# A change to a kernel

A Trainium2 kernel in raw Bass. Each change is traced through the code before it is run; then its result is given, and at the end why.

## The inputs

The reference program's inputs, by name, type and shape:

~~~text
x: float32 [16, 256, 256]
ctx_1024: float32 [16, 256, 256]
g_xattn: float32 [1]
g_ffn: float32 [1]
L0_xattn_w_q: float32 [256, 256]
L0_xattn_b_q: float32 [256]
L0_xattn_w_k: float32 [256, 256]
L0_xattn_b_k: float32 [256]
L0_xattn_w_v: float32 [256, 256]
L0_xattn_b_v: float32 [256]
L0_xattn_w_o: float32 [256, 256]
L0_xattn_b_o: float32 [256]
L0_ffn_conf_w: float32 [8, 256]
L0_ffn_conf_b: float32 [8]
L0_ffn_gate_w: float32 [8, 1024, 256]
L0_ffn_up_w: float32 [8, 1024, 256]
L0_ffn_down_w: float32 [8, 256, 1024]
L0_ffn_wealth: float32 [8]
~~~

## The kernel

This version passes the check below. Parts that the changes do not touch are left out, as marked.

~~~python
import concourse.bass as bass
from concourse import mybir
from contextlib import ExitStack
BATCHES, SEQ, D = 16, 256, 256
HEADS, DK = 16, 16
EXPERTS, INNER = 8, 1024
P = 128
TOKENS = BATCHES * SEQ
HC = D // P
QT = SEQ // P
SLOT = 32
GROUPS = HEADS * SLOT // P
HPG = P // SLOT
STACK = 64
HPP = P // STACK
HPAIRS = HEADS // HPP
# ... lines 17 to 20 left out
ROW = 272
COMB = D
TOKCOL = D + EXPERTS
NCONST = 19
BLOCKS = P // DK // HPP
UNIT = HPAIRS + 4
# ... lines 27 to 33 left out
i32 = mybir.dt.int32
# ... lines 35 to 37 left out
def build_program(nc, x, ctxT, wq, wk, wv, wo, bq, bk, bv, bo, confT, conf_b, wealth, g_attn, g_ffn,
                  gate_T, up_T, down_T, ident, tri, expert_row, expert_no, token_no, ones_at, pick_rows, pad_rows, out):
    disp = nc.dram_tensor("dispatched", [EXPERTS * REGION, ROW], fp32, kind="Internal").ap()
    acc = nc.dram_tensor("accumulated", [TOKENS + P, D], fp32, kind="Internal").ap()
    with ExitStack() as keep:
        def sb(stack, name, shape, dt=fp32):
            return stack.enter_context(nc.sbuf_tensor(name, shape, dt))
        def sem(name):
            return keep.enter_context(nc.semaphore(name))
        stage = sb(keep, "stage", [P, WCOLS])
        idn = sb(keep, "idn", [P, P])
        counts = sb(keep, "counts", [P, EXPERTS], i32)
        tiles = sb(keep, "tiles", [P, EXPERTS], i32)
# ... lines 51 to 54 left out
        def load_third(eng, e, n):
            of = (gate_T, up_T, down_T)[n][e].rearrange("(c p) n -> p c n", p=P)
            eng.dma_start(stage[:, n * third:(n + 1) * third].rearrange("p (c n) -> p c n", c=of.shape[1]),
                          of).then_inc(s_stage[n], 16)
        def high_third(eng, e, n, hi):
            eng.wait_ge(s_stage[n], 16 * (e + 1))
            part = slice(n * third, (n + 1) * third)
            nc.scalar.activation(hi[:, part], stage[:, part], ACT.Copy).then_inc(s_hi, 1)
        def rest_third(eng, e, n, hi, lo):
            eng.wait_ge(s_hi, 3 * e + n + 1)
            part = slice(n * third, (n + 1) * third)
            eng.tensor_tensor(lo[:, part], stage[:, part], hi[:, part].bitcast(fp32), ALU.subtract).then_inc(s_split, 1)
# ... lines 67 to 71 left out
class Alone:
    def __init__(self, eng, name, seen):
        self.eng, self.seen, self.register = eng, seen, eng.alloc_register(name)
    def wait_ge(self, semaphore, value):
        if not isinstance(value, int):
            self.eng.reg_mov(self.register, value)
            value = self.register
        self.eng.wait_ge(*self.seen)
        self.eng.wait_ge(semaphore, value)
def attention_stage(nc, sb_in, sem, load_third, disp, acc, x, ctxT, wq, wk, wv, wo,
                    bq, bk, bv, bo, confT, conf_b, wealth, g_attn, g_ffn, ident, tri,
                    expert_row, expert_no, token_no, ones_at, pick_rows, pad_rows, idn, counts, tiles):
    with ExitStack() as own:
        def sb(name, shape, dt=fp32):
            return sb_in(own, name, shape, dt)
        x_all = sb("x_all", [P, BATCHES, QT, D])
        cT = [sb(f"ctxT{i}", [P, HC, SEQ]) for i in range(2)]
        wq_s = sb("wq_s", [P, HC, D])
        wk_s = sb("wk_s", [P, HC, D])
        wv_s = sb("wv_s", [P, HC, D])
        wo_s = sb("wo_s", [P, HC, D])
        bq_s = sb("bq_s", [P, HC])
        bk_s = sb("bk_s", [P, HC])
        bv_s = sb("bv_s", [P, D])
        bo_s = sb("bo_s", [P, D])
        conf_s = sb("conf_s", [P, HC, EXPERTS])
        cb_s = sb("cb_s", [P, QT, EXPERTS])
        wealth_s = sb("wealth_s", [P, QT, EXPERTS])
        eoff = sb("eoff", [P, QT, EXPERTS])
# ... lines 101 to 107 stand in the diff
        minus_half = sb("minus_half", [P, QT])
        stats = sb("stats", [P, QT, 6])
        mv = sb("mv", [P, QT, 2])
# ... lines 111 to 115 left out
        shift2 = sb("shift2", [P, QT])
        xn = sb("xn", [P, QT, D])
# ... lines 118 to 121 left out
        q = [sb(f"queries{i}", [P, HPAIRS, SEQ], f32r) for i in range(2)]
        k = [sb(f"keys{i}", [P, HPAIRS, SEQ], f32r) for i in range(2)]
        picks = {what: sb(f"picks_{what}", [P, BLOCKS, P], f32r) for what in ("Q high", "Q rest", "K high", "K rest")}
# ... lines 125 to 127 left out
        v = [sb(f"values{i}", [P, QT, HEADS, SLOT]) for i in range(2)]
        probs = [sb(f"probs{i}", [P, HPG, QT, SEQ]) for i in range(2)]
        oS = sb("oS", [P, GROUPS, SEQ])
# ... lines 131 to 137 stand in the diff
        bids = sb("bids", [P, QT, EXPERTS])
        t8 = sb("t8", [P, QT, EXPERTS])
        u8 = sb("u8", [P, QT, EXPERTS])
# ... lines 141 to 148 stand in the diff
        dv = sb("dv", [P, QT])
        ed = sb("ed", [P, QT])
        w1 = sb("w1", [P, QT])
        c8 = sb("c8", [P, QT, EXPERTS])
        w2 = sb("w2", [P, QT])
        posf = sb("posf", [P, 2, QT])
        posi = sb("posi", [P, 2, QT], i32)
# ... lines 156 to 158 left out
        misc = own.enter_context(nc.psum_tensor("misc", [P, 2, 256], fp32))
        names = """x_loaded ctx_loaded consts_loaded pads_loaded pads_stored consts_made constants_ready
            misc_written misc_read ln_stats ln_chain ln_scaled ln_done ln2_chain ln2_stats ln2_scaled
            ln2_done bias_added q_split k_split high_chain unit_written unit_read picks_loaded shifted max_scored max_taken pv_done pv_read
            sums_inverted x2_stored sigmoid_half_ready route_chain masks_ready second_ready
# ... lines 164 to 171 stand in the diff
            def free(self, eng, what):
                n = self.before + self.order.index(what)
                if not (isinstance(n, int) and n == 0):
                    eng.wait_ge(s["misc_read"], n)
            def after(self, what):
                return self.before + (self.order.index(what) + 1)
            def written(self, eng, what):
                eng.wait_ge(s["misc_written"], self.after(what))
            def read(self, eng, what):
                eng.wait_ge(s["misc_read"], self.after(what))
        def first_unit(b):
            last = isinstance(b, int) and b == BATCHES - 1
            return b * UNIT + 8 if not last else b * UNIT + 4
        def after_all(use):
            return use.before + len(use.order)
# ... lines 187 to 207 stand in the diff
            return isinstance(b, int) and b == 0
        def chain(eng, name, each, b):
            n = [0]
            def link(instruction):
                n[0] += 1
                assert n[0] <= each
                instruction.then_inc(s[name], 1)
                eng.wait_ge(s[name], b * each + n[0])
# ... lines 216 to 218 left out
        def _(sp):
            def load_x(b):
                sp.dma_start(x_all[:, b], x[b].rearrange("(t p) d -> p t d", p=P)).then_inc(s["x_loaded"], 16)
            load_x(0)
            sp.dma_start(probs[0][:], pick_rows).then_inc(s["picks_loaded"], 16)
            sp.dma_start(cT[0][:], ctxT[0].rearrange("(c p) s -> p c s", p=P)).then_inc(s["ctx_loaded"], 16)
            consts = ((idn[:], ident), (wq_s[:], wq.rearrange("(c p) n -> p c n", p=P)), (bq_s[:], bq),
# ... lines 226 to 231 left out
                      (tri_s[:], tri), (tok[:], token_no), (ones_row[:], ones_at))
            assert len(consts) == NCONST
            for to, of in consts:
                sp.dma_start(to, of).then_inc(s["consts_loaded"], 16)
            sp.dma_start(pads[:], pad_rows).then_inc(s["pads_loaded"], 16)
            def load_ctx(b, par):
                sp.wait_ge(s["ctx_loaded"], b * 16)
                sp.dma_start(cT[par][:], ctxT[bass.ds(b, 1)].rearrange("o (c p) s -> p (o c) s", p=P)).then_inc(s["ctx_loaded"], 16)
            load_ctx(1, 1)
            sp.wait_ge(s["x_loaded"], 16)
            load_x(1)
            def store_shift(b, par, use):
                use.read(sp, "MT")
                for u in range(HPP):
                    row_ = u * STACK + SHIFT
                    sp.dma_start(q[par][row_:row_ + 1].bitcast(fp32), max_rows[u * HPAIRS:(u + 1) * HPAIRS].bitcast(fp32)).then_inc(s["shifted"], 16)
# ... lines 248 to 255 stand in the diff
            def store_residual(b, use):
# ... lines 257 to 266 stand in the diff
                    store_shift(b + 1, 1 - par, use)
            over_batches(sp, body)
            store_residual(BATCHES - 1, EPILOGUE)
            sp.wait_ge(s["counted"], 1)
            for e in range(EXPERTS):
                n = sp.value_load(counts[0:1, e:e + 1], min_val=0, max_val=TOKENS)
                sp.dma_start(disp[bass.ds(n + e * REGION, TILE)].rearrange("(t p) d -> p t d", p=P),
                             pads[:].unsqueeze(1).to_broadcast([P, TT, ROW])).then_inc(s["pads_stored"], 16)
            sp.wait_ge(s["x2_stored"], 16 * BATCHES)
            sp.wait_ge(s["pads_stored"], 16 + 16 * EXPERTS)
        @block.tensor
        def _(pe):
            mm = nc.tensor.matmul
            def turn(source, what, use):
                use.free(pe, what)
                for t in range(QT):
                    for c in range(HC):
                        last = nc.tensor.transpose(misc[:, c, t * P:(t + 1) * P], source[:, t, c * P:(c + 1) * P], idn[:])
                last.then_inc(s["misc_written"], 1)
            def turn_x(b, use):
                pe.wait_ge(s["ln_done"], b * QT + QT)
                turn(xn, "TX", use)
            def project(weights, source, what, use):
                use.free(pe, what)
                for o in range(HC):
                    for c in range(HC):
                        last = mm(misc[:, o, :], weights[:, c, o * P:(o + 1) * P], source[:, c, :], start=c == 0, stop=c == HC - 1)
                last.then_inc(s["misc_written"], 1)
            def project_q(use):
                use.read(pe, "TX")
                project(wq_s, xT, "Q", use)
            def project_k(b, par, use):
                pe.wait_ge(s["ctx_loaded"], b * 16 + 16)
                project(wk_s, cT[par], "K", use)
            def project_v(par, use):
                use.free(pe, "V")
                for t in range(QT):
                    for c in range(HC):
                        last = mm(misc[:, t, :], cT[par][:, c, t * P:(t + 1) * P], wv_s[:, c, :], start=c == 0, stop=c == HC - 1)
                last.then_inc(s["misc_written"], 1)
            def write_unit(n):
                if not (isinstance(n, int) and n < 2):
                    pe.wait_ge(s["unit_read"], n - 1)
            def stack(b, what, unit):
                for c in range(HC):
                    if c == 0:
                        pe.wait_ge(s["q_split" if what == "Q" else "k_split"], b + 1)
                    write_unit(unit + c)
                    for i in range(BLOCKS):
                        mm(scores[:, c, i, :], picks[what + " high"][:, i, :], high[what][:, c, :], start=True, stop=False)
                        last = mm(scores[:, c, i, :], picks[what + " rest"][:, i, :], rest[what][:, c, :], start=False, stop=True)
                    last.then_inc(s["unit_written"], 1)
            def max_scores(b, par, pair, units):
                if pair == 0:
                    pe.wait_ge(s["unit_read"], units)
                if not (is_first(b) and pair == 0):
                    pe.wait_ge(s["max_taken"], b * HPAIRS + pair)
                for t in range(QT):
                    for u in range(HPP):
                        r = slice(u * STACK, u * STACK + SHIFT)
                        last = mm(maxps[:, u, t, :], q[par][r, pair, t * P:(t + 1) * P], k[par][r, pair, :], start=True, stop=True)
                last.then_inc(s["max_scored"], 1)
            def turn_maxima(b, use):
                pe.wait_ge(s["max_taken"], b * HPAIRS + HPAIRS)
                use.free(pe, "MT")
                for t in range(QT):
                    last = nc.tensor.transpose(misc[0:HEADS, 0, t * P:(t + 1) * P], max_neg[:, t, :], idn[:])
                last.then_inc(s["misc_written"], 1)
            def score(b, par, pair):
                if pair == 0:
                    pe.wait_ge(s["shifted"], b * (16 * HPP) + 16 * HPP)
                write_unit(first_unit(b) + pair)
                for t in range(QT):
                    for u in range(HPP):
                        r = slice(u * STACK, (u + 1) * STACK)
                        last = mm(scores[:, pair % 2, u * QT + t, :], k[par][r, pair, t * P:(t + 1) * P], q[par][r, pair, :],
                                  start=True, stop=True)
                last.then_inc(s["unit_written"], 1)
            def weigh(b, par, g):
                pe.wait_ge(s["unit_read"], first_unit(b) + (2 * g + 2))
                if not (is_first(b) and g == 0):
                    pe.wait_ge(s["pv_read"], b * GROUPS + g)
                for t in range(QT):
                    for j in range(HPG):
                        last = mm(pv[j * SLOT:(j + 1) * SLOT, 0:SEQ], v[par][:, t, g * HPG + j, :], probs[g % 2][:, j, t, :],
                                  start=t == 0, stop=t == QT - 1)
                last.then_inc(s["pv_done"], 1)
            def turn_heads(b, t, use):
# ... lines 355 to 357 left out
                for g in range(GROUPS):
                    last = nc.tensor.transpose(misc[:, g // 2, (g % 2) * P:(g % 2 + 1) * P], oS[:, g, t * P:(t + 1) * P], idn[:])
                last.then_inc(s["misc_written"], 1)
            def turn_normed(use):
                use.read(pe, "TO1")
                turn(on, "TN", use)
            def attn_out(use):
                use.read(pe, "TN")
                use.free(pe, "WO")
                for t in range(QT):
# ... lines 368 to 376 stand in the diff
                for t in range(QT):
                    for c in range(HC):
                        last = mm(misc[:, t, 0:EXPERTS], x2T[:, c, t * P:(t + 1) * P], conf_s[:, c, :], start=c == 0, stop=c == HC - 1)
                last.then_inc(s["misc_written"], 1)
            def ranks(b, use):
# ... lines 382 to 388 stand in the diff
                last.then_inc(s["misc_written"], 1)
            pe.wait_ge(s["consts_loaded"], 16 * NCONST)
            pe.wait_ge(s["constants_ready"], 1)
            for b, use in ((0, PRO0), (1, PRO1)):
# ... lines 393 to 395 left out
                stack(b, "K", 4 * b)
                stack(b, "Q", 4 * b + 2)
            project_v(0, PRO2)
# ... lines 399 to 405 stand in the diff
                score(b, par, 0)
                if nxt:
                    project_v(1 - par, use)
                max_of_next(0)
                score(b, par, 1)
                if back:
                    turn_heads(b - 1, 0, use)
                max_of_next(1)
                if back:
                    turn_heads(b - 1, 1, use)
                score(b, par, 2)
                if back:
                    turn_normed(use)
                max_of_next(2)
                if ahead:
                    project_k(b + 2, par, use)
                score(b, par, 3)
                weigh(b, par, 0)
                if ahead:
# ... lines 425 to 430 stand in the diff
                score(b, par, 5)
                if ahead:
                    project_q(use)
                weigh(b, par, 1)
# ... lines 435 to 465 stand in the diff
        def _(act):
            def exps(b, pair):
                act.wait_ge(s["unit_written"], first_unit(b) + (pair + 1))
                g = pair // 2
                if not (is_first(b) and g < 2):
# ... lines 471 to 474 left out
            def read_stack(par, what, unit):
                to, bias = (q, 0.0) if what == "Q" else (k, ones_row[:, 0:1])
                for c in range(HC):
                    act.wait_ge(s["unit_written"], unit + (c + 1))
                    nc.scalar.activation(to[par][:, c * BLOCKS:(c + 1) * BLOCKS, :], scores[:, c], ACT.Identity,
                                         bias=bias).then_inc(s["unit_read"], 1)
            def norm_x(b):
                act.wait_ge(s["ln_scaled"], b + 1)
# ... lines 483 to 494 stand in the diff
                nc.scalar.activation(to, misc[:], ACT.Copy).then_inc(s["misc_read"], 1)
            def read_dense(b, what, bias, scale, use):
                use.written(act, what)
                if not is_first(b):
                    act.wait_ge(s["q_split" if what == "Q" else "k_split"], b)
                for c in range(HC):
                    last = nc.scalar.activation(dense[what][:, c, :], misc[:, c, :], ACT.Identity, bias=bias[:, c:c + 1], scale=scale)
                last.then_inc(s["misc_read"], 1)
            def read_q(b, use):
                read_dense(b, "Q", bqs, DK ** -0.5, use)
            def read_k(b, use):
                read_dense(b, "K", bk_s, 1.0, use)
# ... lines 507 to 509 left out
            def sigmoid(use):
                use.read(act, "LG")
                nc.scalar.activation(ez[:], z[:], ACT.Exp, scale=-1.0).then_inc(s["sigmoid_half_ready"], 1)
            def second_weight(b):
                act.wait_ge(s["masks_ready"], b + 1)
                nc.scalar.activation(ed[:], dv[:], ACT.Exp).then_inc(s["second_ready"], 1)
# ... lines 516 to 519 left out
            for b, use in ((0, PRO0), (1, PRO1)):
                read_k(b, use)
                norm_x(b)
                read_whole(xT[:], "TX", use)
# ... lines 524 to 530 stand in the diff
                if back:
                    read_whole(oT[:], "TN", use)
                if ahead:
                    read_k(b + 2, use)
                exps(b, 3)
                if ahead:
                    norm_x(b + 2)
                read_pv(b, 0)
# ... lines 539 to 567 stand in the diff
        @block.vector
        def _(dve):
            V = nc.vector
            alone = Alone(dve, "dve_awaited", (s["consts_made"], 2))
            both8 = [P, QT, EXPERTS]
            def spread(column):
                return column[:].unsqueeze(2).to_broadcast(both8)
            def stats_x(b):
                alone.wait_ge(s["x_loaded"], b * 16 + 16)
                if not is_first(b):
                    alone.wait_ge(s["ln_stats"], b)
                link = chain(alone, "ln_chain", QT, b)
                for t in range(QT):
                    link(V.bn_stats(stats[:, t, :], of_batch(b, t)))
                if not is_first(b):
                    alone.wait_ge(s["ln_done"], b * QT)
                for t in range(QT):
                    last = V.bn_aggr(mv[:, t, :], stats[:, t, :])
                last.then_inc(s["ln_stats"], 1)
            def norm_heads(b, t, use):
                use.written(dve, f"TO{t}")
                heads = misc[:].rearrange("p a (h c) -> p (a h) c", c=SLOT)
# ... lines 590 to 593 left out
            def residual(b, use):
                use.written(dve, "WO")
                dve.wait_ge(s["bias_added"], b + 1)
                if not is_first(b):
                    dve.wait_ge(s["ln2_done"], b * QT)
                xb = x_all[:, bass.ds(b, 1)].rearrange("p o t d -> p (o t d)")
                V.scalar_tensor_tensor(xb, misc[:].rearrange("p t d -> p (t d)"), tg[:, 0:1], xb,
                                       ALU.mult, ALU.add).then_inc(s["misc_read"], 1)
                use.read(alone, "WO")
                link = chain(alone, "ln2_chain", QT, b)
                for t in range(QT):
                    link(V.bn_stats(stats2[:, t, :], of_batch(b, t)))
# ... lines 606 to 608 left out
            def read_v(par, use):
                use.written(dve, "V")
                for t in range(QT):
                    last = V.tensor_tensor(v[par][:, t, :, 0:DK], misc[:, t, :].rearrange("p (h d) -> p h d", d=DK),
                                           bv_s[:].rearrange("p (h d) -> p h d", d=DK), ALU.add)
                last.then_inc(s["misc_read"], 1)
            def maxima(b, pair):
                dve.wait_ge(s["max_scored"], b * HPAIRS + (pair + 1))
                to = max_neg[:].rearrange("p t (u n) -> p u t n", u=HPP)[:, :, :, pair]
                V.tensor_reduce(to, maxps[:], AX.X, ALU.max, negate=True).then_inc(s["max_taken"], 1)
            def read_maxima(b, use):
                use.written(dve, "MT")
                if not is_first(b):
                    dve.wait_ge(s["shifted"], b * (16 * HPP))
                V.tensor_copy(max_rows[:], misc[0:HEADS, 0, :]).then_inc(s["misc_read"], 1)
            def read_logits(b, use):
                use.written(dve, "LG")
                V.tensor_tensor(z[:], misc[:, :, 0:EXPERTS], cb_s[:], ALU.add).then_inc(s["misc_read"], 1)
            def top_two(b):
                dve.wait_ge(s["sigmoid_half_ready"], b + 1)
                link = chain(dve, "route_chain", 14, b)
                link(V.tensor_scalar(t8[:], ez[:], 1.0, None, ALU.add))
                link(V.reciprocal(u8[:], t8[:]))
                link(V.tensor_tensor(bids[:], u8[:], wealth_s[:], ALU.mult))
                link(V.tensor_reduce(v1[:], bids[:], AX.X, ALU.max))
                link(V.tensor_tensor(t8[:], bids[:], spread(v1), ALU.is_equal))
                link(V.scalar_tensor_tensor(u8[:], t8[:], -float(EXPERTS), eno[:], ALU.mult, ALU.add))
                link(V.tensor_reduce(r1[:], u8[:], AX.X, ALU.min))
                link(V.tensor_tensor(m1[:], u8[:], spread(r1), ALU.is_equal))
                link(V.scalar_tensor_tensor(bids[:], m1[:], FAR, bids[:], ALU.mult, ALU.add))
                link(V.tensor_reduce(v2[:], bids[:], AX.X, ALU.max))
                V.tensor_tensor(dv[:], v2[:], v1[:], ALU.subtract)
                link(V.tensor_tensor(t8[:], bids[:], spread(v2), ALU.is_equal))
                link(V.scalar_tensor_tensor(u8[:], t8[:], -float(EXPERTS), eno[:], ALU.mult, ALU.add))
# ... lines 643 to 653 stand in the diff
                link(V.tensor_reduce(posf[:, 0, :], t8[:], AX.X, ALU.add))
                link(V.tensor_tensor(t8[:], m2[:], u8[:], ALU.mult))
                link(V.tensor_reduce(posf[:, 1, :], t8[:], AX.X, ALU.add))
                V.tensor_copy(posi[:], posf[:])
                dve.wait_ge(s["second_ready"], b + 1)
                link(V.tensor_scalar(w2[:], ed[:], 1.0, None, ALU.add))
                link(V.reciprocal(w1[:], w2[:]))
                link(V.tensor_scalar(w1[:], w1[:], tg[:, 1:2], None, ALU.mult))
# ... lines 662 to 670 stand in the diff
                for m, part in enumerate(("high", "rest")):
# ... lines 672 to 725 stand in the diff
            link(V.tensor_single_scalar(tiles[:], tiles[:], TILE.bit_length() - 1, ALU.arith_shift_right))
            V.tensor_scalar(tiles[:], tiles[:], 1, None, ALU.max).then_inc(s["counted"], 1)
            dve.wait_ge(s["counted"], 1)
        @block.gpsimd
        def _(pool):
            G = nc.gpsimd
            alone = Alone(pool, "pool_awaited", (s["consts_made"], 2))
            def scale_of(b, name, stats_ready, mv_, rstd_, shift_, done):
                alone.wait_ge(s[stats_ready], b + 1)
                link = chain(alone, name, 3, b)
                link(G.tensor_scalar(rstd_[:], mv_[:, :, 1], EPS, None, ALU.add))
# ... lines 737 to 741 left out
            def add_bias(b):
                pool.wait_ge(s["ln_done"], b * QT + QT)
                xb = x_all[:, bass.ds(b, 1)].rearrange("p o t d -> p (o t) d")
                G.tensor_tensor(xb, xb, bo_s[:].unsqueeze(1).to_broadcast([P, QT, D]), ALU.add).then_inc(s["bias_added"], 1)
            def split(b, what, use, units):
                alone.wait_ge(s["misc_read"], use.after(what))
                if not is_first(b):
                    alone.wait_ge(s["unit_written"], units)
                G.tensor_copy(high[what][:], dense[what][:]).then_inc(s["high_chain"], 1)
# ... lines 751 to 762 stand in the diff
            pool.wait_ge(s["consts_loaded"], 16 * NCONST)
            pool.wait_ge(s["consts_made"], 2)
            G.tensor_scalar(bo_s[:], bo_s[:], tg[:, 0:1], None, ALU.mult).then_inc(s["values_made"], 1)
            pool.wait_ge(s["values_made"], 1)
            for b, use in ((0, PRO0), (1, PRO1)):
                scale_x(b)
# ... lines 769 to 775 stand in the diff
                if back:
# ... lines 777 to 788 stand in the diff
        def sb(name, shape, dt=fp32):
            return sb_in(own, name, shape, dt)
        hi = [sb(f"w_hi{i}", [P, WCOLS], f32r) for i in range(2)]
        lo = [sb(f"w_lo{i}", [P, WCOLS], f32r) for i in range(2)]
        xg = sb("xg", [P, TT, ROW])
# ... lines 794 to 800 left out
        token = sb("token", [P, TT], i32)
        y = sb("y", [P, TT, D])
        noted_weight = sb("noted_weight", [P, TT])
        noted_token = sb("noted_token", [P, TT], i32)
# ... lines 805 to 828 left out
        def over_tiles(eng, name, tile, before_expert=None):
            n = eng.alloc_register(name)
            eng.reg_mov(n, 0)
            for e in range(EXPERTS):
                if before_expert:
                    before_expert(e)
                tile(e, 0, eng.snap(n), True)
                eng.reg_add(n, n, 1)
                count = eng.value_load(tiles[0:1, e:e + 1], min_val=1, max_val=TOKENS // TILE)
                with eng.If(count > 1):
                    with eng.Fori(1, count) as j:
                        tile(e, j, eng.snap(n), False)
                        eng.reg_add(n, n, 1)
            return eng.snap(n)
        block = own.enter_context(nc.Block())
        @block.sync
        def _(sp):
            def load_rows(first_row):
                sp.dma_start(xg[:], disp[bass.ds(first_row, TILE)].rearrange("(t p) d -> p t d", p=P)).then_inc(s_rows, 16)
            def tile(e, j, n, first):
                sp.wait_ge(s_noted, n)
                load_rows(j * TILE + e * REGION)
            total = over_tiles(sp, "sp_count", tile)
            sp.wait_ge(s_noted, total)
            load_rows(0)
            sp.wait_ge(s_all, 1)
            half = TOKENS // 2
            flat = out.rearrange("b s d -> (b s) d")
            sp.dma_start(flat[0:half], acc[0:half]).then_inc(s_out, 16)
            sp.wait_ge(s_out, 32)
        @block.tensor
        def _(pe):
            mm = nc.tensor.matmul
# ... lines 862 to 867 left out
            def gate_up(par, pair, n):
                pe.wait_ge(s_made, n * PAIRS + (pair + 1))
                for mat, bank in ((0, gate[pair % 2]), (1, up[pair % 2])):
                    for i in range(2):
                        cols = slice((2 * pair + i) * P, (2 * pair + i + 1) * P)
                        terms = [(w, r, c) for w, r in ((hi, x_hi), (hi, x_lo), (lo, x_hi)) for c in range(HC)]
                        for m, (w, r, c) in enumerate(terms):
                            last = mm(bank[:, i, :], weights(par, w, mat)[:, c, cols], r[:, c, :],
                                      start=m == 0, stop=m == len(terms) - 1)
                last.then_inc(s_pair, 1)
            def contract(par, pair, n):
# ... lines 879 to 881 left out
                for i in (2 * pair, 2 * pair + 1):
                    for t in range(TT):
                        for m, (r, w) in enumerate(((h_hi, hi), (h_lo, hi), (h_hi, lo))):
                            last = mm(down[t][:, 0:D], r[:, i, t * P:(t + 1) * P], weights(par, w, 2)[:, i, :],
# ... lines 886 to 924 left out
        def _(dve):
# ... lines 926 to 929 left out
            def tile(e, j, n, first):
                V.tensor_copy(noted_token[:], xg[:, :, TOKCOL].bitcast(i32))
                V.tensor_copy(noted_weight[:], xg[:, :, COMB + e]).then_inc(s_noted, 1)
# ... lines 933 to 947 left out
                for t in range(TT):
                    V.tensor_scalar(y[:, t, :], down[t][:, 0:D], weight[:, t:t + 1], None, ALU.mult).then_inc(s_y, 1)
# ... lines 950 to 955 left out
        def _(pool):
            pool.wait_ge(s_split, 1)
            alone = Alone(pool, "pool_awaited2", (s_split, 1))
            def tile(e, j, n, first):
                for t in range(TT):
                    pool.wait_ge(s_y, n * TT + (t + 1))
                    alone.wait_ge(s_added, n * (16 * TT) + 16 * t)
                    pool.indirect_dma_start(acc, bass.IndirectOffsetOnAxis(token[:, t:t + 1], axis=0),
                                            y[:, t, :], None, compute_op=ALU.add).then_inc(s_added, 16)
# ... lines 965 to 987 left out
    def on_partitions(row, repeat=1):
# ... lines 989 to 993 left out
        for part in range(2):
# ... lines 995 to 1037 left out
~~~

## The check

Each version is built for the chip and then run in the instruction-level simulator with its race detector on. The run must end, and the outputs must be finite and agree with the reference within bounds. A version can fail by a data race, a semaphore race, a deadlock, NaN or inf, wrong values, a read of memory that it has not written, or a refusal by the build. The simulator fills memory that was never written with NaN and refuses most reads of bytes that still belong to an earlier tile.

## Change 1, to the kernel above

~~~diff
--- before.py
+++ after.py
@@ -101,7 +101,8 @@
         eno = sb("eno", [P, QT, EXPERTS])
         tok = sb("tok", [P, BATCHES * QT], i32)
         tri_s = sb("tri_s", [P, P])
-        ones = sb("ones", [P, P])
+        before = sb("before", [P, P], f32r)
+        ones = sb("ones", [P, P], f32r)
         pads = sb("pads", [P, ROW])
         gates = sb("gates", [P, 2])
         tg = sb("tg", [P, 2])
@@ -131,7 +132,7 @@
         rsum = sb("rsum", [P, QT, HEADS])
         on = sb("on", [P, QT, D])
         oT = sb("oT", [P, HC, SEQ])
-        row = sb("row", [P, QT, ROW])
+        row = [sb(f"row{i}", [P, QT, ROW]) for i in range(2)]
         x2T = sb("x2T", [P, HC, SEQ])
         z = sb("z", [P, QT, EXPERTS])
         ez = sb("ez", [P, QT, EXPERTS])
@@ -141,8 +142,8 @@
         bqs = sb("bqs", [P, HC])
         m1 = sb("m1", [P, QT, EXPERTS])
         m2 = sb("m2", [P, QT, EXPERTS])
-        m12 = sb("m12", [P, QT, EXPERTS])
-        macc = sb("macc", [P, EXPERTS])
+        m12 = sb("m12", [P, QT, EXPERTS], f32r)
+        macc = sb("macc", [P, EXPERTS], f32r)
         v1 = sb("v1", [P, QT])
         v2 = sb("v2", [P, QT])
         r1 = sb("r1", [P, QT])
@@ -164,8 +165,9 @@
             rows_chain rows_ready scattered counts_summed count_chain counted values_made
             scale_chain scale2_chain""".split()
         s = {n: sem(n) for n in names}
-        AHEAD, NEXT, BACK = ["K", "TX", "Q"], ["V", "MT"], ["TO0", "TO1", "TN", "WO", "TX2", "LG", "RK"]
-        FULL = ["V", "TO0", "TO1", "TN", "K", "TX", "WO", "Q", "TX2", "LG", "MT", "RK"]
+        AHEAD, NEXT, LATE = ["K", "TX", "Q"], ["V", "MT"], ["RK"]
+        BACK = ["TO0", "TO1", "TN", "WO", "TX2", "LG"]
+        FULL = ["V", "TO0", "TO1", "TN", "K", "TX", "RK", "WO", "Q", "TX2", "MT", "LG"]
         class Use:
             def __init__(self, order, before):
                 self.order, self.before = order, before
@@ -187,21 +189,25 @@
         PRO0 = Use(AHEAD, 0)
         PRO1 = Use(AHEAD, after_all(PRO0))
         PRO2 = Use(NEXT, after_all(PRO1))
-        ITER0 = Use([n for n in FULL if n not in BACK], after_all(PRO2))
-        before1 = after_all(ITER0)
+        def without(*parts):
+            return [n for n in FULL if not any(n in part for part in parts)]
+        ITER0 = Use(without(BACK, LATE), after_all(PRO2))
+        ITER1 = Use(without(LATE), after_all(ITER0))
+        before2 = after_all(ITER1)
         def full_use(b):
-            return Use(FULL, b * len(FULL) + (before1 - len(FULL)))
-        ITER14 = Use([n for n in FULL if n not in AHEAD], after_all(full_use(BATCHES - 3)))
-        ITER15 = Use(BACK, after_all(ITER14))
-        EPILOGUE = Use(BACK, after_all(ITER15))
+            return Use(FULL, b * len(FULL) + (before2 - 2 * len(FULL)))
+        ITER14 = Use(without(AHEAD), after_all(full_use(BATCHES - 3)))
+        ITER15 = Use(without(AHEAD, NEXT), after_all(ITER14))
+        EPILOGUE = Use(without(AHEAD, NEXT), after_all(ITER15))
+        EPILOGUE2 = Use(LATE, after_all(EPILOGUE))
         def over_batches(eng, body):
-            body(0, 0, ITER0, True, True, False)
-            with eng.Fori(0, BATCHES // 2 - 2) as i:
-                for b, par in ((i * 2 + 1, 1), (i * 2 + 2, 0)):
-                    body(b, par, full_use(b), True, True, True)
-            body(BATCHES - 3, 1, full_use(BATCHES - 3), True, True, True)
-            body(BATCHES - 2, 0, ITER14, False, True, True)
-            body(BATCHES - 1, 1, ITER15, False, False, True)
+            body(0, 0, ITER0, True, True, False, False)
+            body(1, 1, ITER1, True, True, True, False)
+            with eng.Fori(1, BATCHES // 2 - 1) as i:
+                for b, par in ((i * 2, 0), (i * 2 + 1, 1)):
+                    body(b, par, full_use(b), True, True, True, True)
+            body(BATCHES - 2, 0, ITER14, False, True, True, True)
+            body(BATCHES - 1, 1, ITER15, False, False, True, True)
         def of_batch(b, t):
             return x_all[:, bass.ds(b, 1), t, :].rearrange("p o d -> p (o d)")
         def is_first(b):
@@ -248,8 +254,6 @@
             for b in range(2, BATCHES):
                 sp.wait_ge(s["x_loaded"], 16 * b)
                 load_x(b)
-            PRO2.read(sp, "V")
-            load_ctx(2, 0)
             store_shift(0, 0, PRO2)
             sp.wait_ge(s["pads_loaded"], 16)
             sp.dma_start(acc[TOKENS:], pads[:, 0:D]).then_inc(s["pads_stored"], 16)
@@ -257,10 +261,10 @@
                 use.read(sp, "WO")
                 sp.dma_start(acc[bass.ds(b * SEQ, SEQ)].rearrange("(t p) d -> p t d", p=P),
                              x_all[:, bass.ds(b, 1)].rearrange("p o t d -> p (o t) d")).then_inc(s["x2_stored"], 16)
-            def body(b, par, use, ahead, nxt, back):
-                if ahead and not (isinstance(b, int) and b + 3 >= BATCHES):
-                    use.read(sp, "V")
-                    load_ctx(b + 3, 1 - par)
+            def body(b, par, use, ahead, nxt, back, late):
+                if ahead:
+                    sp.wait_ge(s["misc_written"], use.before)
+                    load_ctx(b + 2, par)
                 if back:
                     store_residual(b - 1, use)
                 if nxt:
@@ -368,9 +372,9 @@
                     for c in range(HC):
                         last = mm(misc[:, t, :], oT[:, c, t * P:(t + 1) * P], wo_s[:, c, :], start=c == 0, stop=c == HC - 1)
                 last.then_inc(s["misc_written"], 1)
-            def turn_x2(b, use):
+            def turn_x2(b, par, use):
                 pe.wait_ge(s["ln2_done"], b * QT + QT)
-                turn(row, "TX2", use)
+                turn(row[par], "TX2", use)
             def logits(use):
                 use.read(pe, "TX2")
                 use.free(pe, "LG")
@@ -382,7 +386,7 @@
                 pe.wait_ge(s["masks_ready"], b + 1)
                 use.free(pe, "RK")
                 for t in range(QT):
-                    mm(misc[:, t, 0:EXPERTS], tri_s[:], m12[:, t, :], start=True, stop=False)
+                    mm(misc[:, t, 0:EXPERTS], before[:], m12[:, t, :], start=True, stop=False)
                     if t == 1:
                         mm(misc[:, t, 0:EXPERTS], ones[:], m12[:, 0, :], start=False, stop=False)
                     last = mm(misc[:, t, 0:EXPERTS], ones[:], macc[:], start=False, stop=True)
@@ -399,7 +403,7 @@
             for pair in range(HPAIRS):
                 max_scores(0, 0, pair, 4)
             turn_maxima(0, PRO2)
-            def body(b, par, use, ahead, nxt, back):
+            def body(b, par, use, ahead, nxt, back, late):
                 def max_of_next(pair):
                     if nxt:
                         max_scores(b + 1, 1 - par, pair, first_unit(b))
@@ -425,6 +429,8 @@
                     turn_x(b + 2, use)
                 max_of_next(3)
                 score(b, par, 4)
+                if late:
+                    ranks(b - 2, use)
                 if back:
                     attn_out(use)
                 max_of_next(4)
@@ -435,31 +441,30 @@
                 max_of_next(5)
                 score(b, par, 6)
                 if back:
-                    turn_x2(b - 1, use)
+                    turn_x2(b - 1, 1 - par, use)
                 max_of_next(6)
                 score(b, par, 7)
                 max_of_next(7)
                 weigh(b, par, 2)
-                if back:
-                    logits(use)
+                if ahead:
+                    stack(b + 2, "K", first_unit(b) + HPAIRS)
                 if nxt:
                     turn_maxima(b + 1, use)
-                if ahead:
-                    stack(b + 2, "K", first_unit(b) + HPAIRS)
                 weigh(b, par, 3)
+                if back:
+                    logits(use)
                 if ahead:
                     stack(b + 2, "Q", first_unit(b) + (HPAIRS + 2))
-                if back:
-                    ranks(b - 1, use)
             over_batches(pe, body)
             last_batch = BATCHES - 1
             turn_heads(last_batch, 0, EPILOGUE)
             turn_heads(last_batch, 1, EPILOGUE)
             turn_normed(EPILOGUE)
+            ranks(last_batch - 1, EPILOGUE)
             attn_out(EPILOGUE)
-            turn_x2(last_batch, EPILOGUE)
+            turn_x2(last_batch, last_batch % 2, EPILOGUE)
             logits(EPILOGUE)
-            ranks(last_batch, EPILOGUE)
+            ranks(last_batch, EPILOGUE2)
             pe.wait_ge(s["counts_summed"], 2 * BATCHES)
             mm(misc[:, 0, 0:EXPERTS], ones[:], macc[:], start=True, stop=True).then_inc(s["misc_written"], 1)
         @block.scalar
@@ -483,12 +488,12 @@
                 for t in range(QT):
                     nc.scalar.activation(xn[:, t, :], of_batch(b, t), ACT.Identity,
                                          bias=shift[:, t:t + 1], scale=rstd[:, t:t + 1]).then_inc(s["ln_done"], 1)
-            def norm_x2(b):
+            def norm_x2(b, par):
                 act.wait_ge(s["ln2_scaled"], b + 1)
-                if not is_first(b):
-                    act.wait_ge(s["scattered"], b * (16 * 2 * QT))
-                for t in range(QT):
-                    nc.scalar.activation(row[:, t, 0:D], of_batch(b, t), ACT.Identity, bias=shift2[:, t:t + 1],
+                if not (isinstance(b, int) and b < 2):
+                    act.wait_ge(s["scattered"], (b - 1) * (16 * 2 * QT))
+                for t in range(QT):
+                    nc.scalar.activation(row[par][:, t, 0:D], of_batch(b, t), ACT.Identity, bias=shift2[:, t:t + 1],
                                          scale=rstd2[:, t:t + 1]).then_inc(s["ln2_done"], 1)
             def read_whole(to, what, use):
                 use.written(act, what)
@@ -524,7 +529,7 @@
                 read_q(b, use)
                 read_stack(b, "K", 4 * b)
                 read_stack(b, "Q", 4 * b + 2)
-            def body(b, par, use, ahead, nxt, back):
+            def body(b, par, use, ahead, nxt, back, late):
                 exps(b, 0)
                 exps(b, 1)
                 exps(b, 2)
@@ -539,29 +544,30 @@
                 if ahead:
                     read_whole(xT[:], "TX", use)
                 exps(b, 4)
+                if late:
+                    second_weight(b - 2)
                 exps(b, 5)
                 if ahead:
                     read_q(b + 2, use)
                 read_pv(b, 1)
                 if back:
-                    norm_x2(b - 1)
+                    norm_x2(b - 1, 1 - par)
                 exps(b, 6)
                 if back:
                     read_whole(x2T[:], "TX2", use)
                 exps(b, 7)
                 read_pv(b, 2)
-                if back:
-                    sigmoid(use)
                 if ahead:
                     read_stack(par, "K", first_unit(b) + HPAIRS)
                 read_pv(b, 3)
                 if back:
-                    second_weight(b - 1)
+                    sigmoid(use)
                 if ahead:
                     read_stack(par, "Q", first_unit(b) + (HPAIRS + 2))
             over_batches(act, body)
             read_whole(oT[:], "TN", EPILOGUE)
-            norm_x2(BATCHES - 1)
+            second_weight(BATCHES - 2)
+            norm_x2(BATCHES - 1, (BATCHES - 1) % 2)
             read_whole(x2T[:], "TX2", EPILOGUE)
             sigmoid(EPILOGUE)
             second_weight(BATCHES - 1)
@@ -643,11 +649,13 @@
                 link(V.tensor_reduce(r1[:], u8[:], AX.X, ALU.min))
                 link(V.tensor_tensor(m2[:], u8[:], spread(r1), ALU.is_equal))
                 V.tensor_tensor(m12[:], m1[:], m2[:], ALU.add).then_inc(s["masks_ready"], 1)
-            def positions(b, use):
+            def positions(b, par, use):
                 use.written(dve, "RK")
+                if not is_first(b):
+                    dve.wait_ge(s["scattered"], b * (16 * 2 * QT))
                 V.tensor_tensor(u8[:], misc[:, :, 0:EXPERTS], eoff[:], ALU.add).then_inc(s["misc_read"], 1)
                 for t in range(QT):
-                    V.tensor_tensor(macc[:], macc[:], m12[:, t, :], ALU.add).then_inc(s["counts_summed"], 1)
+                    V.tensor_tensor(macc[:], macc[:].bitcast(fp32), m12[:, t, :].bitcast(fp32), ALU.add).then_inc(s["counts_summed"], 1)
                     dve.wait_ge(s["counts_summed"], b * QT + (t + 1))
                 link = chain(dve, "rows_chain", 11, b)
                 link(V.tensor_tensor(t8[:], m1[:], u8[:], ALU.mult))
@@ -662,9 +670,9 @@
                 link(V.tensor_tensor(w2[:], w1[:], ed[:], ALU.mult))
                 link(V.tensor_tensor(t8[:], m1[:], spread(w1), ALU.mult))
                 link(V.tensor_tensor(c8[:], m2[:], spread(w2), ALU.mult))
-                link(V.tensor_copy(row[:, :, TOKCOL:TOKCOL + 1].bitcast(i32),
+                link(V.tensor_copy(row[par][:, :, TOKCOL:TOKCOL + 1].bitcast(i32),
                                    tok[:, bass.ds(b * QT, QT)].unsqueeze(2)))
-                V.tensor_tensor(row[:, :, COMB:COMB + EXPERTS], t8[:], c8[:], ALU.add).then_inc(s["rows_ready"], 1)
+                V.tensor_tensor(row[par][:, :, COMB:COMB + EXPERTS], t8[:], c8[:], ALU.add).then_inc(s["rows_ready"], 1)
             dve.wait_ge(s["picks_loaded"], 16)
             loaded = probs[0][:].rearrange("p m t (h c) -> p m (t h) c", c=P)
             for n, what in enumerate("QK"):
@@ -672,54 +680,62 @@
                     V.tensor_copy(picks[f"{what} {part}"][:], loaded[:, 2 * n + m])
             V.memset(v[0][:], 1.0)
             V.memset(v[1][:], 1.0)
-            V.memset(macc[:], 0.0)
-            V.memset(row[:, :, D:], 0.0)
+            V.memset(macc[:].bitcast(fp32), 0.0)
+            for rows in row:
+                V.memset(rows[:, :, D:], 0.0)
             V.memset(minus_half[:], -0.5)
-            V.memset(ones[:], 1.0).then_inc(s["constants_ready"], 1)
+            V.memset(ones[:].bitcast(fp32), 1.0).then_inc(s["constants_ready"], 1)
             dve.wait_ge(s["constants_ready"], 1)
             dve.wait_ge(s["consts_loaded"], 16 * NCONST)
             dve.wait_ge(s["consts_made"], 2)
+            V.tensor_copy(before[:], tri_s[:])
             stats_x(0)
             stats_x(1)
             read_v(0, PRO2)
             for pair in range(HPAIRS):
                 maxima(0, pair)
             read_maxima(0, PRO2)
-            def body(b, par, use, ahead, nxt, back):
-                def maxima_of_next(*pairs):
+            def body(b, par, use, ahead, nxt, back, late):
+                def max_of_next(pair):
                     if nxt:
-                        for pair in pairs:
-                            maxima(b + 1, pair)
-                if ahead:
-                    stats_x(b + 2)
+                        maxima(b + 1, pair)
                 if nxt:
                     read_v(1 - par, use)
-                maxima_of_next(0)
+                max_of_next(0)
                 if back:
                     norm_heads(b - 1, 0, use)
-                maxima_of_next(1)
+                if ahead:
+                    stats_x(b + 2)
+                max_of_next(1)
                 if back:
                     norm_heads(b - 1, 1, use)
-                maxima_of_next(2, 3)
+                max_of_next(2)
+                if late:
+                    top_two(b - 2)
+                max_of_next(3)
                 if back:
                     residual(b - 1, use)
-                maxima_of_next(4, 5, 6, 7)
-                if back:
-                    read_logits(b - 1, use)
+                max_of_next(4)
+                if late:
+                    positions(b - 2, par, use)
+                max_of_next(5)
+                max_of_next(6)
+                max_of_next(7)
                 if nxt:
                     read_maxima(b + 1, use)
                 if back:
-                    top_two(b - 1)
-                    positions(b - 1, use)
+                    read_logits(b - 1, use)
             over_batches(dve, body)
             b = BATCHES - 1
             norm_heads(b, 0, EPILOGUE)
             norm_heads(b, 1, EPILOGUE)
+            top_two(b - 1)
             residual(b, EPILOGUE)
+            positions(b - 1, 1 - b % 2, EPILOGUE)
             read_logits(b, EPILOGUE)
             top_two(b)
-            positions(b, EPILOGUE)
-            dve.wait_ge(s["misc_written"], EPILOGUE.before + len(BACK) + 1)
+            positions(b, b % 2, EPILOGUE2)
+            dve.wait_ge(s["misc_written"], after_all(EPILOGUE2) + 1)
             link = chain(dve, "count_chain", 4, 0)
             link(V.tensor_copy(counts[:], misc[:, 0, 0:EXPERTS]))
             link(V.tensor_scalar(tiles[:], misc[:, 0, 0:EXPERTS], float(TILE - 1), None, ALU.add))
@@ -751,12 +767,12 @@
                 alone.wait_ge(s["high_chain"], b * 2 + (1 if what == "K" else 2))
                 G.tensor_tensor(rest[what][:], dense[what][:], high[what][:].bitcast(fp32),
                                 ALU.subtract).then_inc(s["q_split" if what == "Q" else "k_split"], 1)
-            def scatter(b):
+            def scatter(b, par):
                 alone.wait_ge(s["rows_ready"], b + 1)
                 for t in range(QT):
                     for c in range(2):
                         pool.indirect_dma_start(disp, bass.IndirectOffsetOnAxis(posi[:, c, t:t + 1], axis=0),
-                                                row[:, t, :], None).then_inc(s["scattered"], 16)
+                                                row[par][:, t, :], None).then_inc(s["scattered"], 16)
             for n in range(3):
                 load_third(pool, 0, n)
             pool.wait_ge(s["constants_ready"], 1)
@@ -769,7 +785,7 @@
                 split(b, "K", use, 4 * b - 2)
                 split(b, "Q", use, 4 * b)
                 add_bias(b)
-            def body(b, par, use, ahead, nxt, back):
+            def body(b, par, use, ahead, nxt, back, late):
                 if ahead:
                     scale_x(b + 2)
                     split(b + 2, "K", use, first_unit(b) - 2)
@@ -777,12 +793,14 @@
                     scale_of(b - 1, "scale2_chain", "ln2_stats", mv2, rstd2, shift2, "ln2_scaled")
                 if ahead:
                     split(b + 2, "Q", use, first_unit(b))
+                if late:
+                    scatter(b - 2, par)
+                if ahead:
                     add_bias(b + 2)
-                if back:
-                    scatter(b - 1)
             over_batches(pool, body)
             scale_of(BATCHES - 1, "scale2_chain", "ln2_stats", mv2, rstd2, shift2, "ln2_scaled")
-            scatter(BATCHES - 1)
+            scatter(BATCHES - 2, BATCHES % 2)
+            scatter(BATCHES - 1, (BATCHES - 1) % 2)
             pool.wait_ge(s["scattered"], BATCHES * 16 * 2 * QT)
 def expert_stage(nc, sb_in, sem, load_third, high_third, rest_third, disp, acc, idn, tiles, s_split, out):
     with ExitStack() as own:
~~~

### Trace

1. Hunks in order.
- 101: adds `before` (f32r, 512 B a partition); `ones` becomes f32r.
- 131: `row` becomes two buffers, 2176 B more.
- 141: `m12` and `macc` become f32r.
- 164: `FULL` is reordered; RK moves to `LATE`, between TX and WO.
- 187: new `ITER1`, `EPILOGUE2`, a loop from b = 2 and a `late` flag.
- 248, 257: context loads of batch b+2 into `cT[par]`, gated on `misc_written`.
- 368, 382: PE reads `row[par]` and `before`.
- 399-435: PE places `ranks(b - 2)` after score 4, before `attn_out`; `logits` moves to the end; the epilogue follows suit.
- 483-539: ACT gets `row[par]` with a `scattered` wait one batch looser; `second_weight(b - 2)` after exps 4; `sigmoid` later.
- 643-672: DVE `positions` gains a `scattered` wait, bitcasts and `row[par]`; memsets go through bitcasts; `before` is copied.
- DVE body: `top_two(b - 2)` after maxima 2, `residual(b - 1)` after maxima 3, `positions(b - 2)` after maxima 4, `read_logits` last.
- 751-777: Pool scatters batch b-2 from `row[par]`.

2. Operands and space. Is an f32r tensor written through an fp32 view a new kind of access? The passing code already fills `q[par]` (f32r) by a DMA into a `.bitcast(fp32)` view. `m12` and `before` are written by vector instructions under their f32r dtype. The matmuls in `ranks` have both operands f32r, and `macc` is read on DVE through `.bitcast(fp32)`. The writer of `before` is `V.tensor_copy(before[:], tri_s[:])`, after the `consts_loaded` wait; its first reader waits on `masks_ready`, incremented later on DVE. Growth is 2688 B a partition; the full total cannot be formed, since several allocations are left out.

3. Does the counting of `misc` uses come out? PRO0 takes 3 (to 3), PRO1 3 (to 6), PRO2 2 (to 8). ITER0 is V, K, TX, MT, ending at 12. ITER1 is FULL without RK, 11 uses, ending at 23, so `before2` = 23. `full_use(2)` gives 2*12 + 23 - 24 = 23. `full_use(13)` begins at 155 and ends at 167, where ITER14 starts. The arithmetic is consistent.

4. Does PE write in the order of `FULL`? Body: V, TO0, TO1, TN, K, TX, RK, WO, Q, TX2, MT, LG. That equals the new list, and in b = 0 and 1 the filtered lists agree too.

5. Context loads. In body b, `load_ctx(b + 2, par)` overwrites batch b's context. Its last reader is `project_v` of batch b, in body b-1 (PRO2 for b = 0). `sp.wait_ge(s["misc_written"], use.before)` requires every earlier use written, that V among them. In body 0 this is `misc_written` ≥ 8. No overwrite before the read is left open.

6. First trips, b = 0 and b = 1, where `late` is False. Body 1 on DVE: read_v, TO0, TO1, `residual(0)` on WO, `read_maxima(2)`, `read_logits(0)`. PE writes V, TO0, TO1, TN, K, TX, WO, Q, TX2, MT, LG. MT precedes LG on both sides. ACT reads TN, K, TX, Q, TX2 in that order, then `sigmoid(0)` waits for LG read, which DVE supplies after weigh 3 and `logits`. All printed waits can be met, and `misc_read` reaches 23.

7. First late trip, b = 2, `use.before` = 23. Targets for writes: V 24, TO0 25, TO1 26, TN 27, K 28, TX 29, RK 30, WO 31. Who reads RK, and where does that stand relative to the reader of WO? PE issues `ranks(b - 2, use)` and then `attn_out(use)`. The latter has `use.free(pe, "WO")`, which is `eng.wait_ge(s["misc_read"], n)` with n = 23 + index of WO = 23 + 7 = 30. Seven reads of this use are needed: V, TO0, TO1, TN, K, TX and RK.

8. The RK read is `V.tensor_tensor(u8[:], misc[:, :, 0:EXPERTS], eoff[:], ALU.add).then_inc(s["misc_read"], 1)` in `positions`. On DVE, body 2 runs `top_two(0)`, `max_of_next(3)`, `residual(1, use)`, `max_of_next(4)`, then `positions(0, ...)`. `residual` starts with `use.written(dve, "WO")`, that is `misc_written` ≥ 23 + 8 = 31. The 31st increment comes only from the `attn_out(use)` of body 2.

9. Can anything else release either side? `misc_read` stands at 29 after TX (ACT's `read_whole(xT...)`). The next reader by use order is `positions`; ACT's `read_q` waits for Q written (32), `read_whole(x2T)` for 33. PE is in order and stops at the wait for 30, so no other write of `misc` can lift `misc_written` from 30 to 31. DVE runs its stream in order and stops at 31 before reaching `positions`. Pool's `scale_of(1, ...)` waits on `ln2_stats` from `residual(1)`, so it is behind the same knot. The cycle is closed: PE waits on `positions(0)`, DVE waits on `attn_out`.

10. Does `ranks(0)` itself get that far? It waits `masks_ready` ≥ 1. `top_two(0)` precedes `residual(1)` on DVE and needs `sigmoid_half_ready` ≥ 1, supplied at the end of ACT's body 1. So RK is written (30), and the stop is exactly at WO. If some earlier wait failed instead, the stall would only come sooner.

11. The epilogue has the same order: `residual(b, EPILOGUE)` then `positions(b - 1, ...)`, with EPILOGUE = TO0, TO1, TN, RK, WO, TX2, LG. It would lock in the same manner, but is never reached.

12. Other new accesses. `norm_x2(b, par)` waits `scattered` ≥ (b-1)*64, so the scatters through batch b-2, the last user of `row[par]`, are complete. `positions(b)` waits b*64 before writing the single `posi`, ordering it after scatter of batch b-1, which reads it. `z` and `ez` are held: `read_logits(b - 1)` follows `top_two(b - 2)` on DVE, and `sigmoid` waits for that LG read. No race is visible before body 2.

13. Weighing. The wait cycle does not depend on timing: on every schedule PE stops at `misc_read` ≥ 30 and DVE at `misc_written` ≥ 31 in the first trip of the loop. The residual doubts are a build refusal over f32r and lines left out, both weaker. The forecast is that the run never finishes and is reported as a deadlock.

Verdict before the run: it deadlocks (chance of passing: 3 in 100).

### Result

The version deadlocked.

~~~text
DeadlockException: Deadlock detected!
simulate(): machine quiescent with 22 timeline(s) still parked — deadlock:
  Core 0: PE waits for ACT, ACT waits for PE.
  The program has branches, so an instruction said to be still to come may never run.
  Core 0: PE is stuck at I-1078 (Matmult, kernel.py:373): misc_read (Sem113) is 30 and must be >= 31. ACT I-2093 (Activation, kernel.py:500) adds 1 on each pass of its loop, and ACT is stuck in that loop at I-2144; 47 more instructions would add to it.
  Core 0: ACT is stuck at I-2144 (EventSemaphore, just before kernel.py:478): unit_written (Sem126) is 37 and must be >= 38. PE I-935 (Matmult, kernel.py:346) adds 1 on each pass of its loop, and PE is stuck in that loop at I-1078; 39 more instructions would add to it.
  Core 0: PL is stuck at I-3724 (TensorScalarPtr, kernel.py:752): ln2_stats (Sem119) is 1 and must be >= 2. DVE I-2803 (BNStatsAggregate, kernel.py:613) would add 1, but comes 13 instructions after I-2777, w
~~~

## Trying a fix

Steps 7 to 9 found this cycle. `attn_out` at line 373 lacks only RK's read. ITER0 holds five uses, Q included, so `before2` is 24 and the wait is 31. ACT's 38 is pair 5's exps, behind PE. The cut message's I-2777 is likely `residual`; the epilogue repeats the order.

~~~diff
--- before.py
+++ after.py
@@ -714,9 +714,9 @@
                     top_two(b - 2)
                 max_of_next(3)
+                if late:
+                    positions(b - 2, par, use)
                 if back:
                     residual(b - 1, use)
                 max_of_next(4)
-                if late:
-                    positions(b - 2, par, use)
                 max_of_next(5)
                 max_of_next(6)
@@ -731,6 +731,6 @@
             norm_heads(b, 1, EPILOGUE)
             top_two(b - 1)
+            positions(b - 1, 1 - b % 2, EPILOGUE)
             residual(b, EPILOGUE)
-            positions(b - 1, 1 - b % 2, EPILOGUE)
             read_logits(b, EPILOGUE)
             top_two(b)
~~~

DVE now reads RK before it waits for WO, as `FULL` and PE have it. `positions(b - 2)` also needs `second_ready`, which follows exps 4, and score 4 precedes `ranks`. Its `scattered` wait counts only scatters of the previous body. `residual` then feeds Pool's `scale_of`, ahead of this body's scatter, so no new cycle appears. No count or space changes. The remaining risk is a race or rounding fault in later trips that the lock hid. Chance of passing: 86 in 100.

The patched version passed the check.

The run confirms that reading RK before waiting for WO lets it end; it was not run on a chip. The epilogue swap was not tested alone. The patch cures the fault. `residual(b - 1)` now stands behind `second_ready` and `scattered`. Moving `ranks` behind `attn_out`, in `FULL` and in the epilogue too, is another way. "counts only scatters of the previous body" is false: it counts batches 0 to b-3. I-2777 rested on a guess. The message names ACT, which also adds to `misc_read`, but the read that is missing is that of RK, on DVE.

## Why change 1 failed

The rule comes from the code: PE and DVE must take the uses of `misc` in the same order, because `free` counts all earlier reads and each engine runs its stream in order.

Before the change RK came last in `FULL`, and `ranks` and `positions` both came after the logits, so no later use stood ahead of the RK read.

A chip would hang too: each wait needs an increment queued behind the other.

The trace in hindsight. Steps 7 to 9 found the real cycle, but their counts are one too low.

Step 3 is false: "ITER0 is V, K, TX, MT, ending at 12" omits Q. ITER0 ends at 13 and ITER1 at 24, so `full_use(2)` gives 24 and `full_use(13)` runs from 156 to 168.

The slip carries on. Step 6's "reaches 23" is 24. Step 7's "`use.before` = 23" is 24, and its write targets from "V 24" to "WO 31" are V 25 to WO 32. Steps 7 and 8's "n = 23 + index of WO = 23 + 7 = 30" and "≥ 23 + 8 = 31" are 31 and 32. Step 8's "31st increment" is the 32nd.

Step 9's "29 after TX" is 30, with Q at 33 and TX2 at 34. Its PE and DVE stops at 30 and 31, and its lift of `misc_written` "from 30 to 31", are 31 and 32. Step 10's RK "written (30)" is 31. Step 13's "`misc_read` ≥ 30" and "`misc_written` ≥ 31" are likewise 31 and 32.

The result settles that the build accepted the f32r operands. Step 11's epilogue deadlock was never reached by a run; the patched version removes that order.

To carry over. When a change reorders uses of one buffer handed over by a running count, list the writer's order and each in-order reader's order side by side, and check that no engine waits for a later use before reading an earlier one.
